# A change to a kernel

A Trainium2 kernel in raw Bass. Each change is traced through the code before it is run; then its result is given, and at the end why.

## The inputs

From the reference program:

~~~python
kernel_name = 'mk_sandwich_d1_jaxref_r4_3a0c24'
~~~

The reference program's inputs, by name, type and shape:

~~~text
L0_attn_x: float32 [16, 1024, 256]
L0_attn_Wq: float32 [256, 256]
L0_attn_Wk: float32 [256, 256]
L0_attn_Wv: float32 [256, 256]
L0_attn_Wo: float32 [256, 256]
L0_attn_lambda_q1: float32 [8]
L0_attn_lambda_k1: float32 [8]
L0_attn_lambda_q2: float32 [8]
L0_attn_lambda_k2: float32 [8]
L0_attn_subln_g: float32 [16]
L0_ffn_gate_w: float32 [32, 256]
L0_ffn_gate_b: float32 [32]
L0_ffn_w1: float32 [32, 257, 1024]
L0_ffn_w2: float32 [32, 1025, 256]
~~~

## The kernel

This version passes the check below. Parts that the changes do not touch are left out, as marked.

~~~python
import math
from contextlib import ExitStack
import numpy as np
import concourse.bass as bass
from concourse import mybir
F32 = mybir.dt.float32
BF16 = mybir.dt.bfloat16
ALU = mybir.AluOpType
ACT = mybir.ActivationFunctionType
AX = mybir.AxisListType
P = 128
S, D = 1024, 256
HEADS, HD = 16, 8
QKH = 2 * HEADS
VD = 2 * HD
EXPERTS, HIDDEN, TOPK = 32, 1024, 8
TILES = S // P
KC = D // P
HALF = S // 2
PARTS = 3
# ... lines 21 to 25 left out
EPS = 1e-5
THETA = 0.0001
SWAP = [i ^ 1 for i in range(32)]
def stack_loads(queue, q_scr, k_scr, first_head, q_stack, k_stack, loaded):
    heads_q = q_scr[bass.ds(first_head, QUAD)].rearrange("(pair c) r d s -> c (r d) pair s", c=2)
    heads_k = k_scr[bass.ds(first_head, QUAD)].rearrange("(pair c) r d s -> c (r d) pair s", c=2)
    for c in range(2):
        row = STACK * c
        for parts in (3, 2, 1):
            rows = parts * HD
            queue.dma_start(q_stack[row:row + rows, :, :], heads_q[c, 0:rows]).then_inc(loaded, 16)
            row += rows
        row = STACK * c
        for part, copies in enumerate((3, 2, 1)):
            for _ in range(copies):
                queue.dma_start(k_stack[row:row + HD, :, c, :],
                                heads_k[c, part * HD:(part + 1) * HD]).then_inc(loaded, 16)
                row += HD
STACK_DMAS = 2 * (3 + 6)
def clear_stacks(engine, q_stack, k_stack, v, attn_t, zeros, cleared):
    engine.memset(k_stack[:], 0.0).then_inc(cleared, 1)
    engine.memset(v[:, :, :, VD * TILES:], 1.0).then_inc(cleared, 1)
    engine.memset(attn_t[:], 0.0).then_inc(cleared, 1)
    engine.memset(zeros[:], 0.0).then_inc(cleared, 1)
    engine.wait_ge(cleared, 4)
    shifts = slice(PRODUCTS, PRODUCTS + 2 * PARTS)
    engine.memset(k_stack[PRODUCTS:PRODUCTS + PARTS, :, :, 0, :], 1.0).then_inc(cleared, 1)
    engine.memset(k_stack[shifts, :, :, 1, :], 1.0).then_inc(cleared, 1)
    engine.wait_ge(cleared, 6)
    engine.memset(k_stack[PRODUCTS:PRODUCTS + PARTS, :, :, 1, :], 0.0).then_inc(cleared, 1)
    engine.wait_ge(cleared, CLEARED)
CLEARED = 7
class Build:
    def __init__(self, nc, io, batches):
        self.nc, self.io, self.B = nc, io, batches
        def scratch(name, shape, dtype):
            return nc.dram_tensor(name, shape, dtype).ap()
        b = batches
        self.q_scr = scratch("q_parts", (b * QKH, PARTS, HD, S), BF16)
        self.k_scr = scratch("k_parts", (b * QKH, PARTS, HD, S), BF16)
        self.v_scr = scratch("v_tiles", (b * HEADS, P, VD * TILES), F32)
        self.max_scr = scratch("max_parts", (b * QKH // QUAD, PARTS, QUAD, S), BF16)
        self.attn_scr = scratch("attention", (b * D, S), F32)
        self.x1_scr = scratch("x1", (b * S, D), F32)
        self.pick_scr = scratch("picked", (b * EXPERTS, S), F32)
# ... lines 71 to 76 stand in the diff
            def sem(name):
                return ctx.enter_context(nc.semaphore("pr_" + name))
# ... lines 79 to 124 stand in the diff
                            x_loaded[u], 16)
                    for ch in range(CHUNKS):
                        scr = self.q_scr if ch < KC else self.k_scr
                        heads = P // HD
# ... lines 129 to 295 stand in the diff
        BUFS = 4
        AHEAD = 2
        GROUPS = 2 * TILES
        LAG = 2
        HEAD = 8
        HALVES = 2 * 2 * GROUPS
        SLOTS = 3
        E_BUFS = 8
        E_GROUPS = E_BUFS // 2
        TRIES = QUAD * TILES
        BLK = 32
        BLOCKS = HALF // BLK
        ROW_DMAS = 3
        loops = quads // BUFS - 1
        with ExitStack() as ctx:
            def sb(name, shape, dt=F32):
                return ctx.enter_context(nc.sbuf_tensor("at_" + name, shape, dt))
            def sem(name):
                return ctx.enter_context(nc.semaphore("at_" + name))
            q_stack, k_stack = sb("q_stack", [P, BUFS, 2, S], BF16), sb("k_stack", [P, BUFS, 2, 2, S], BF16)
            v = sb("v", [P, BUFS, 2, 2 * VD * TILES])
            e = sb("e", [P, E_BUFS, S])
            largest, largest_t = sb("largest", [P, 2, TRIES]), sb("largest_t", [P, BLK])
            zeros, negated, rest = sb("zeros", [P, BLK]), sb("negated", [P, BLK]), sb("rest", [P, BLK])
            parts = sb("parts", [P, PARTS, BLK], BF16)
# ... lines 321 to 325 left out
            sixteen_eps, minus_half = sb("sixteen_eps", [P, BLOCKS]), sb("minus_half", [P, BLOCKS])
            out = sb("out", [P, 2, HALF])
            lam_in, lam_prod = sb("lam_in", [P, 4, HD]), sb("lam_prod", [P, 2, HD])
            lam_dot, lam_exp, neg_lam = sb("lam_dot", [P, 2]), sb("lam_exp", [P, 2]), sb("neg_lam", [P, 1])
            ps_e = ctx.enter_context(nc.psum_tensor("at_ps_e", [P, SLOTS, HALF], F32))
            ps_m = ctx.enter_context(nc.psum_tensor("at_ps_m", [P, 2, S], F32))
            ps_o = ctx.enter_context(nc.psum_tensor("at_ps_o", [P, HALF], F32))
            cleared, lam_loaded, lam_dots, lam_exps = sem("cleared"), sem("lam_loaded"), sem("lam_dots"), sem("lam_exps")
            lam_done, lam_step, pool_set = sem("lam_done"), sem("lam_step"), sem("pool_set")
            stacks_loaded = [sem(f"stacks_loaded{u}") for u in range(BUFS)]
            rows_loaded = [sem(f"rows_loaded{u}") for u in range(BUFS)]
# ... lines 337 to 340 left out
            max_stored, inverse_done, attn_done, out_done = (sem("max_stored"), sem("inverse_done"), sem("attn_done"),
                                                             sem("out_done"))
            out_stored, pool_step = [sem("out_stored0"), sem("out_stored1")], sem("pool_step")
            SPLIT_STEPS, FINISH_STEPS = 4, 10
            block = ctx.enter_context(nc.Block())
            @block.sync
            def _(sp):
# ... lines 348 to 365 left out
                def store(n, u):
                    sp.wait_ge(out_done, n + 1)
                    for g in range(QUAD):
                        rows = self.attn_scr[bass.ds(2 * VD * n + VD * (g // 2), VD)]
                        sp.dma_start(rows[:, (g % 2) * HALF:(g % 2 + 1) * HALF],
                                     out[32 * g:32 * g + VD, u % 2]).then_inc(out_stored[u % 2], 16)
# ... lines 372 to 390 left out
            def _(pool):
# ... lines 392 to 395 left out
                def split(n, base):
                    pool.wait_ge(max_turned, n + 1)
                    nc.gpsimd.tensor_tensor(negated[:], zeros[:], largest_t[:], ALU.subtract).then_inc(pool_step, 1)
                    if not (isinstance(n, int) and n == 0):
                        pool.wait_ge(max_stored, 16 * (P // BLK) * n)
                    nc.gpsimd.tensor_tensor(parts[:, 0], zeros[:], largest_t[:], ALU.subtract).then_inc(pool_step, 1)
                    pool.wait_ge(pool_step, base + 2)
                    nc.gpsimd.tensor_tensor(rest[:], negated[:], parts[:, 0], ALU.subtract).then_inc(pool_step, 1)
                    pool.wait_ge(pool_step, base + 3)
                    nc.gpsimd.tensor_tensor(parts[:, 1], rest[:], zeros[:], ALU.add).then_inc(pool_step, 1)
                    pool.wait_ge(pool_step, base + 4)
                    nc.gpsimd.tensor_tensor(parts[:, 2], rest[:], parts[:, 1], ALU.subtract).then_inc(split_done, 1)
# ... lines 408 to 600 left out
        nc, io, B = self.nc, self.io, self.B
# ... lines 602 to 605 left out
        turns = B // TURN
        BANKS = TILES // 2
        SIDE = TILES // 2
# ... lines 609 to 611 left out
            def sb(name, shape, dt=F32):
                return ctx.enter_context(nc.sbuf_tensor("ro_" + name, shape, dt))
            def sem(name):
                return ctx.enter_context(nc.semaphore("ro_" + name))
            ident = sb("ident", [P, P])
            wo_in, wo = sb("wo_in", [P, KC, D]), sb("wo", [P, KC, D])
            gain, gate_w, gate_b = sb("gain", [P, 1]), sb("gate_w", [P, KC, EXPERTS]), sb("gate_b", [ROWS, 1])
            eps, minus_half, zeros = sb("eps", [P, TILES]), sb("minus_half", [P, TILES]), sb("zeros", [P, TILES])
            attn = sb("attn", [P, 2, KC, S])
            x_in = sb("x_in", [P, 2, TILES, D])
            y_stats, y_mv = sb("y_stats", [P, TILES, 6]), sb("y_mv", [P, TILES, 2])
            y_var, y_rstd = sb("y_var", [P, TILES]), sb("y_rstd", [P, TILES])
# ... lines 624 to 627 left out
            xn = sb("xn", [P, TURN, TILES, D])
            xn_t = sb("xn_t", [P, PAIR, KC, S])
# ... lines 630 to 638 left out
            const_loaded, pool_set, wo_done = sem("const_loaded"), sem("pool_set"), sem("wo_done")
            attn_loaded, x_loaded = [sem("attn_loaded0"), sem("attn_loaded1")], [sem("x_loaded0"), sem("x_loaded1")]
            y_done, y_var_done, y_rstd_done = sem("y_done"), sem("y_var_done"), sem("y_rstd_done")
            z_done, x1_done, x_var_done, x_rstd_done = sem("z_done"), sem("x1_done"), sem("x_var_done"), sem("x_rstd_done")
# ... lines 643 to 648 left out
            passed, pe_passed = sem("passed"), sem("pe_passed")
# ... lines 650 to 922 left out
    def experts(self):
        nc, io, B = self.nc, self.io, self.B
# ... lines 925 to 927 left out
        with ExitStack() as ctx:
            def sb(name, shape, dt=F32):
                return ctx.enter_context(nc.sbuf_tensor("ex_" + name, shape, dt))
            def sem(name):
                return ctx.enter_context(nc.semaphore("ex_" + name))
            ident, one_hot = sb("ident", [P, P]), sb("one_hot", [EXPERTS, EXPERTS, 32])
# ... lines 934 to 939 left out
            ps_t = ctx.enter_context(nc.psum_tensor("ex_ps_t", [P, JC, P], F32))
            ps_o = ctx.enter_context(nc.psum_tensor("ex_ps_o", [P, HALF], F32))
            const_loaded = sem("const_loaded")
            w1_loaded, w2_loaded = [sem("w1_loaded0"), sem("w1_loaded1")], [sem("w2_loaded0"), sem("w2_loaded1")]
            staged, h_done, gelu_done, t_done, t_copied = (sem("staged"), sem("h_done"), sem("gelu_done"), sem("t_done"),
                                                           sem("t_copied"))
            o_done, o_copied, stored = sem("o_done"), sem("o_copied"), [sem("stored0"), sem("stored1")]
# ... lines 947 to 991 left out
            def _(dve):
                dve.sem_inc(o_copied, 1)
                with dve.Fori(0, quads // 2) as i:
                    for u in range(2):
                        q = 2 * i + u
                        dve.wait_ge(t_done, q + 1 + 1)
                        dve.wait_ge(o_done, q + 2)
                        nc.vector.tensor_copy(hidden_t[:], ps_t[:]).then_inc(t_copied, 1)
                        dve.wait_ge(o_done, q + 1 + 2)
                        dve.wait_ge(stored[u], 64 * i + 64)
                        nc.vector.tensor_copy(out[:, u], ps_o[:, 0:D]).then_inc(o_copied, 1)
            @block.tensor
            def _(pe):
                pe.sem_inc(h_done, 2)
                pe.sem_inc(o_done, 2)
                pe.sem_inc(t_done, 1)
                pe.wait_ge(const_loaded, 64)
                with pe.Fori(0, quads // 2) as i:
                    for u in range(2):
# ... lines 1011 to 1013 left out
                        for half in range(2):
                            cols = slice(half * HALF, (half + 1) * HALF)
                            for k in range(KC + 1):
                                for j in range(4):
                                    out_j = ps_h[32 * j:32 * j + 32, cols]
                                    if k < KC:
                                        last = nc.tensor.matmul(out_j, tokens[:, u, k, j], w1[:, u, j, k, cols],
                                                                start=(k == 0), stop=False, tile_position=(0, 32 * j))
                                    else:
                                        last = nc.tensor.matmul(out_j, own[:, u, j], b1[:, cols], start=False, stop=True,
                                                                tile_position=(0, 32 * j))
                        last.then_inc(h_done, 1)
                        pe.wait_ge(gelu_done, q + 1)
                        for k in range(JC):
                            last = nc.tensor.transpose(ps_t[:, k], hidden[:, k * P:(k + 1) * P], ident[:])
                        last.then_inc(t_done, 1)
                        pe.wait_ge(t_copied, q + 1)
                        pe.wait_ge(w2_loaded[u], 64 * (i + 1))
                        pe.wait_ge(o_copied, q + 1)
                        for k in range(JC + 1):
                            for j in range(4):
                                out_j = ps_o[32 * j:32 * j + 32, 0:D]
                                if k < JC:
                                    last = nc.tensor.matmul(out_j, hidden_t[:, k, 32 * j:32 * j + 32], w2[:, u, j, k],
                                                            start=(k == 0), stop=False, tile_position=(0, 32 * j))
                                else:
                                    last = nc.tensor.matmul(out_j, own[:, u, j], b2[:], start=False, stop=True,
                                                            tile_position=(0, 32 * j))
# ... lines 1042 to 1134 stand in the diff
    b.project()
    b.attend()
    with nc.sbuf_tensor("merged_t", [P, KC, EXPERTS, 32], F32) as merged_t:
        b.merged_t = merged_t
        b.route()
        b.experts()
    b.scatter()
def constants():
    pos = np.arange(S, dtype=np.float32)[:, None]
    freq = np.float32(1.0) / np.float32(THETA) ** (np.float32(2.0) * np.arange(HD // 2, dtype=np.float32) / np.float32(HD))
    angle = (pos * freq).astype(np.float64)
    cos = np.repeat(np.cos(angle).T, 2, axis=0)
    sin = np.repeat(np.sin(angle).T, 2, axis=0)
    sin[0::2] *= -1.0
    return {
        "ident": np.eye(P, dtype=np.float32),
        "cos": np.tile(cos, (P // HD, 1)).astype(np.float32),
        "sin": np.tile(sin, (P // HD, 1)).astype(np.float32),
        "one_hot": np.repeat(np.eye(EXPERTS, dtype=np.float32)[:, :, None], 32, axis=2),
# ... lines 1154 to 1158 left out
def kernel(**inputs):
# ... lines 1160 to 1165 left out
    io = {name: nc.dram_tensor(f"in_{name}", a.shape, mybir.dt.from_np(a.dtype), kind="ExternalInput").ap()
          for name, a in arrays.items()}
    batches = arrays["x"].shape[0]
    io["out"] = nc.dram_tensor("out", (batches, S, D), F32, kind="ExternalOutput").ap()
# ... lines 1170 to 1172 left out
~~~

## The check

Each version is built for the chip and then run in the instruction-level simulator with its race detector on. The run must end, and the outputs must be finite and agree with the reference within bounds. A version can fail by a data race, a semaphore race, a deadlock, NaN or inf, wrong values, a read of memory that it has not written, or a refusal by the build. The simulator fills memory that was never written with NaN and refuses most reads of bytes that still belong to an earlier tile.

## Change 1, to the kernel above

~~~diff
--- before.py
+++ after.py
@@ -71,6 +71,9 @@
         self.o_scr = scratch("expert_out", (b * EXPERTS, D), F32)
     def project(self):
         nc, io, B = self.nc, self.io, self.B
+        CHUNKS = 2 * KC
+        RING = CHUNKS
+        pairs = B // 2
         with ExitStack() as ctx:
             def sb(name, shape, dt=F32):
                 return ctx.enter_context(nc.sbuf_tensor("pr_" + name, shape, dt))
@@ -79,46 +82,56 @@
             ident = sb("ident", [P, P])
             cos, sin = sb("cos", [P, S]), sb("sin", [P, S])
             w = sb("w", [P, KC, 3, D])
-            eps = sb("eps", [P, 1])
+            eps, minus_half, zeros = sb("eps", [P, TILES]), sb("minus_half", [P, TILES]), sb("zeros", [P, TILES])
             x_in = sb("x_in", [P, 2, TILES, D])
             stats, mean_var = sb("stats", [P, TILES, 6]), sb("mean_var", [P, TILES, 2])
-            std, rstd = sb("std", [P, TILES]), sb("rstd", [P, TILES])
+            var, rstd = sb("var", [P, TILES]), sb("rstd", [P, TILES])
+            shift, bias = sb("shift", [P, TILES]), sb("bias", [P, TILES])
             xn = sb("xn", [P, TILES, D])
             xn_t = sb("xn_t", [P, 2, KC, S])
             swapped, by_cos, by_sin = sb("swapped", [P, 2, S]), sb("by_cos", [P, 2, S]), sb("by_sin", [P, 2, S])
             rotated, rest = sb("rotated", [P, 2, S]), sb("rest", [P, 2, S])
-            parts = sb("parts", [P, 2, PARTS, S], BF16)
+            parts = sb("parts", [P, RING, PARTS, S], BF16)
             v_out = sb("v_out", [P, 2, HEADS * VD * TILES])
             ps_t = ctx.enter_context(nc.psum_tensor("pr_ps_t", [P, 2, HALF], F32))
             ps_q = ctx.enter_context(nc.psum_tensor("pr_ps_q", [P, 2, S], F32))
             ps_v = ctx.enter_context(nc.psum_tensor("pr_ps_v", [P, 2, 2 * D], F32))
-            const_loaded, eps_set = sem("const_loaded"), sem("eps_set")
+            const_loaded, pool_set = sem("const_loaded"), sem("pool_set")
             x_loaded = [sem("x_loaded0"), sem("x_loaded1")]
-            var_ready, std_ready, xn_ready = sem("var_ready"), sem("std_ready"), sem("xn_ready")
+            var_done, rstd_done, xn_ready = sem("var_done"), sem("rstd_done"), sem("xn_ready")
             t_done, t_copied = sem("t_done"), sem("t_copied")
             q_done, q_read = sem("q_done"), sem("q_read")
             v_done, v_copied = sem("v_done"), sem("v_copied")
-            swap_done, sin_done, rest_done, part3_done = (sem("swap_done"), sem("sin_done"), sem("rest_done"),
-                                                          sem("part3_done"))
-            parts_stored = [sem("parts_stored0"), sem("parts_stored1")]
+            swap_done, sin_done, add_done, rest_done = sem("swap_done"), sem("sin_done"), sem("add_done"), sem("rest_done")
+            part1_done, part2_done, part3_done = sem("part1_done"), sem("part2_done"), sem("part3_done")
+            parts_stored = [sem(f"parts_stored{j}") for j in range(RING)]
             v_stored = [sem("v_stored0"), sem("v_stored1")]
-            dve_step = sem("dve_step")
+            dve_step, pool_step, passed = sem("dve_step"), sem("pool_step"), sem("passed")
             x = io["x"].rearrange("b (t p) d -> b p t d", p=P)
-            CHUNKS = 2 * KC
             CONSTS = 6
-            passed = sem("passed")
             block = ctx.enter_context(nc.Block())
+            def batches(eng, slot, drain):
+                def pair(i, first, last):
+                    for u in range(2):
+                        for ch in range(CHUNKS):
+                            slot(2 * i + u, i, u, ch, lambda lag: not first or CHUNKS * u + ch >= lag, not last or u == 0)
+                pair(0, True, pairs == 1)
+                if pairs > 2:
+                    with eng.Fori(1, pairs - 1) as i:
+                        pair(i, False, False)
+                if pairs > 1:
+                    pair(pairs - 1, False, True)
+                drain()
             @block.sync
             def _(sp):
+                sp.dma_start(x_in[:, 0], x[0]).then_inc(x_loaded[0], 16)
                 sp.dma_start(ident[:], io["ident"]).then_inc(const_loaded, 16)
-                sp.dma_start(x_in[:, 0], x[0]).then_inc(x_loaded[0], 16)
                 for j, name in enumerate(("Wq", "Wk", "Wv")):
                     sp.dma_start(w[:, :, j, :], io[name].rearrange("(k p) n -> p k n", p=P)).then_inc(const_loaded, 16)
                 sp.dma_start(cos[:], io["cos"]).then_inc(const_loaded, 16)
                 sp.dma_start(sin[:], io["sin"]).then_inc(const_loaded, 16)
                 sp.dma_start(x_in[:, 1], x[1]).then_inc(x_loaded[1], 16)
-                def batch(i, u, more):
-                    n = 2 * i + u
+                def batch(n, u, more):
                     if more:
                         sp.wait_ge(xn_ready, n + 1)
                         sp.dma_start(x_in[:, u], x[bass.ds(n + 2, 1)].rearrange("o p t d -> (o p) t d")).then_inc(
@@ -129,167 +142,204 @@
                         sp.wait_ge(part3_done, CHUNKS * n + ch + 1 + 2)
                         dst = scr[bass.ds(n * QKH + (ch % KC) * heads, heads)]
                         for r in range(PARTS):
-                            sp.dma_start(dst[:, r], parts[:, ch % 2, r, :]).then_inc(parts_stored[ch % 2], 16)
-                    sp.wait_ge(v_copied, CHUNKS * n + TILES // 2 + 2)
+                            sp.dma_start(dst[:, r], parts[:, ch, r, :]).then_inc(parts_stored[ch], 16)
+                    sp.wait_ge(v_copied, CHUNKS * (n + 1) + 2)
                     sp.dma_start(self.v_scr[bass.ds(n * HEADS, HEADS)].rearrange("h p m -> p h m"),
                                  v_out[:, u].rearrange("p (h m) -> p h m", h=HEADS)).then_inc(v_stored[u], 16)
-                if B > 2:
-                    with sp.Fori(0, B // 2 - 1) as i:
+                if pairs > 1:
+                    with sp.Fori(0, pairs - 1) as i:
                         for u in range(2):
-                            batch(i, u, True)
+                            batch(2 * i + u, u, True)
                 for u in range(2):
-                    batch(B // 2 - 1, u, False)
+                    batch(B - 2 + u, u, False)
+                for j in range(RING):
+                    sp.wait_ge(parts_stored[j], 16 * PARTS * (B + 1))
                 for u in range(2):
-                    sp.wait_ge(parts_stored[u], 16 + 16 * PARTS * 2 * B)
-                    sp.wait_ge(v_stored[u], 16 + 16 * (B // 2))
+                    sp.wait_ge(v_stored[u], 16 * (pairs + 1))
             @block.gpsimd
             def _(pool):
-                nc.gpsimd.memset(eps[:], EPS).then_inc(eps_set, 1)
+                nc.gpsimd.memset(eps[:], EPS).then_inc(pool_set, 1)
+                nc.gpsimd.memset(minus_half[:], -0.5).then_inc(pool_set, 1)
+                nc.gpsimd.memset(zeros[:], 0.0).then_inc(pool_set, 1)
+                pool.wait_ge(pool_set, 3)
                 pool.sem_inc(sin_done, 2)
                 pool.sem_inc(part3_done, 2)
+                def scale(m):
+                    pool.wait_ge(var_done, m + 1)
+                    nc.gpsimd.tensor_tensor(var[:], mean_var[:, :, 1], eps[:], ALU.add).then_inc(pool_step, 1)
+                    pool.wait_ge(pool_step, 3 * m + 1)
+                    if not (isinstance(m, int) and m == 0):
+                        pool.wait_ge(xn_ready, m)
+                    nc.gpsimd.tensor_tensor(rstd[:], var[:], minus_half[:], ALU.pow).then_inc(pool_step, 1)
+                    pool.wait_ge(pool_step, 3 * m + 2)
+                    nc.gpsimd.tensor_tensor(shift[:], mean_var[:, :, 0], rstd[:], ALU.mult).then_inc(pool_step, 1)
+                    pool.wait_ge(pool_step, 3 * m + 3)
+                    nc.gpsimd.tensor_tensor(bias[:], zeros[:], shift[:], ALU.subtract).then_inc(rstd_done, 1)
+                def third_part(c, ch):
+                    pool.wait_ge(part2_done, c + 1)
+                    nc.gpsimd.tensor_tensor(parts[:, ch, 2], rest[:, ch % 2], parts[:, ch, 1], ALU.subtract).then_inc(
+                        part3_done, 1)
+                def slot(n, i, u, ch, has, more):
+                    c = CHUNKS * n + ch
+                    if ch == 1 and more:
+                        scale(n + 1)
+                    pool.wait_ge(swap_done, c + 1)
+                    pool.wait_ge(add_done, c - 1 + 2)
+                    nc.gpsimd.tensor_tensor(by_sin[:, ch % 2], swapped[:, ch % 2], sin[:], ALU.mult).then_inc(sin_done, 1)
+                    if has(3):
+                        third_part(c - 3, (ch - 3) % RING)
+                def drain():
+                    for c in range(CHUNKS * B - 3, CHUNKS * B):
+                        third_part(c, c % RING)
+                scale(0)
                 pool.wait_ge(const_loaded, 16 * CONSTS)
-                def times_sin(n, ch):
-                    c = CHUNKS * n + ch
-                    pool.wait_ge(swap_done, c + 1)
-                    pool.wait_ge(rest_done, c - 1 + 2)
-                    nc.gpsimd.tensor_tensor(by_sin[:, ch % 2], swapped[:, ch % 2], sin[:], ALU.mult).then_inc(sin_done, 1)
-                def third_part(n, ch):
-                    c = CHUNKS * n + ch
-                    pool.wait_ge(rest_done, c + 1 + 2)
-                    nc.gpsimd.tensor_tensor(parts[:, ch % 2, 2], rest[:, ch % 2], parts[:, ch % 2, 1],
-                                            ALU.subtract).then_inc(part3_done, 1)
-                with pool.Fori(0, B) as n:
-                    for ch in range(0, CHUNKS, 2):
-                        for j in range(2):
-                            times_sin(n, ch + j)
-                        for j in range(2):
-                            third_part(n, ch + j)
+                batches(pool, slot, drain)
             @block.scalar
             def _(act):
-                act.wait_ge(eps_set, 1)
                 act.sem_inc(t_copied, 2)
                 act.sem_inc(v_copied, 2)
                 for u in range(2):
                     act.sem_inc(v_stored[u], 16)
-                with act.Fori(0, B // 2) as i:
-                    for u in range(2):
-                        n = 2 * i + u
-                        act.wait_ge(var_ready, n + 1)
-                        nc.scalar.activation(std[:], mean_var[:, :, 1], ACT.Sqrt, bias=eps[:]).then_inc(std_ready, 1)
-                        act.wait_ge(v_done, 4 * (n - 1) + 8)
-                        for j in range(4):
-                            act.wait_ge(t_done, 4 * n + j + 1 + 1)
-                            nc.scalar.copy(xn_t[:, u, j % KC, (j // KC) * HALF:(j // KC + 1) * HALF],
-                                           ps_t[:, j % 2]).then_inc(t_copied, 1)
+                for j in range(RING):
+                    act.sem_inc(parts_stored[j], 16 * PARTS)
+                def normalise(m, u):
+                    act.wait_ge(rstd_done, m + 1)
+                    if not (isinstance(m, int) and m == 0):
+                        act.wait_ge(t_done, TILES // 2 * m)
+                    for t in range(TILES):
+                        last = nc.scalar.activation(xn[:, t], x_in[:, u, t], ACT.Identity, bias=bias[:, t:t + 1],
+                                                    scale=rstd[:, t:t + 1])
+                    last.then_inc(xn_ready, 1)
+                def copy_transposed(m, u, j):
+                    if j == 0:
+                        act.wait_ge(v_done, CHUNKS * (m - 1) + 8)
+                    act.wait_ge(t_done, 4 * m + j + 1)
+                    nc.scalar.copy(xn_t[:, u, j % KC, (j // KC) * HALF:(j // KC + 1) * HALF], ps_t[:, j % 2]).then_inc(
+                        t_copied, 1)
+                def first_part(c, n, ch):
+                    act.wait_ge(add_done, c + 1 + 2)
+                    act.wait_ge(parts_stored[ch], 16 * PARTS * (n + 1))
+                    nc.scalar.copy(parts[:, ch, 0], rotated[:, ch % 2]).then_inc(part1_done, 1)
+                def second_part(c, ch):
+                    act.wait_ge(rest_done, c + 1 + 2)
+                    nc.scalar.copy(parts[:, ch, 1], rest[:, ch % 2]).then_inc(part2_done, 1)
+                def slot(n, i, u, ch, has, more):
+                    c = CHUNKS * n + ch
+                    if has(1):
+                        first_part(c - 1, n if ch else n - 1, (ch - 1) % RING)
+                    if has(2):
+                        second_part(c - 2, (ch - 2) % RING)
+                    if ch == 2 and more:
+                        for j in range(2):
+                            copy_transposed(n + 1, 1 - u, j)
+                    if ch == 0:
                         act.wait_ge(v_stored[u], 16 * i + 16)
-                        v_view = v_out[:, u].rearrange("p (m k) -> p k m", k=TILES)
-                        for pr in range(TILES // 2):
-                            act.wait_ge(v_done, 4 * n + pr + 1 + 8)
-                            nc.scalar.copy(v_view[:, 2 * pr:2 * pr + 2, :],
-                                           ps_v[:, pr % 2].rearrange("p (k m) -> p k m", k=2)).then_inc(v_copied, 1)
+                    act.wait_ge(v_done, CHUNKS * n + ch + 1 + 8)
+                    v_view = v_out[:, u].rearrange("p (m k) -> p k m", k=TILES)
+                    nc.scalar.copy(v_view[:, 2 * ch:2 * ch + 2, :],
+                                   ps_v[:, ch % 2].rearrange("p (k m) -> p k m", k=2)).then_inc(v_copied, 1)
+                    if ch == 1 and more:
+                        normalise(n + 1, 1 - u)
+                    if ch == 2 and more:
+                        for j in range(2, 4):
+                            copy_transposed(n + 1, 1 - u, j)
+                def drain():
+                    c = CHUNKS * B
+                    first_part(c - 1, B - 1, (c - 1) % RING)
+                    second_part(c - 2, (c - 2) % RING)
+                    second_part(c - 1, (c - 1) % RING)
+                normalise(0, 0)
+                for j in range(4):
+                    copy_transposed(0, 0, j)
+                batches(act, slot, drain)
             @block.vector
             def _(dve):
                 dve.sem_inc(q_read, 2)
+                dve.sem_inc(add_done, 2)
                 dve.sem_inc(rest_done, 2)
-                for u in range(2):
-                    dve.sem_inc(parts_stored[u], 16)
-                dve.wait_ge(const_loaded, 16 * CONSTS)
-                def norm(i, u, steps):
-                    n = 2 * i + u
+                def statistics(m, i, u):
                     dve.wait_ge(x_loaded[u], 16 * (i + 1))
                     for t in range(TILES):
                         last = nc.vector.bn_stats(stats[:, t], x_in[:, u, t])
                     last.then_inc(dve_step, 1)
-                    dve.wait_ge(dve_step, steps + 1)
+                    dve.wait_ge(dve_step, m + 1)
+                    if not (isinstance(m, int) and m == 0):
+                        dve.wait_ge(rstd_done, m)
                     dve.sem_inc(passed, 1)
                     for t in range(TILES):
                         last = nc.vector.bn_aggr(mean_var[:, t], stats[:, t])
-                    last.then_inc(var_ready, 1)
-                    dve.wait_ge(std_ready, n + 1)
-                    nc.vector.reciprocal(rstd[:], std[:]).then_inc(dve_step, 1)
-                    dve.wait_ge(dve_step, steps + 2)
-                    dve.wait_ge(t_done, 4 * n + 1)
-                    for t in range(TILES):
-                        last = nc.vector.tensor_scalar(xn[:, t], x_in[:, u, t], mean_var[:, t, 0:1], rstd[:, t:t + 1],
-                                                       ALU.subtract, ALU.mult)
-                    last.then_inc(xn_ready, 1)
-                def swap(n, ch):
+                    last.then_inc(var_done, 1)
+                def add(c, ch):
+                    dve.wait_ge(sin_done, c + 1 + 2)
+                    dve.wait_ge(q_read, c + 1 + 2)
+                    dve.wait_ge(rest_done, c - 1 + 2)
+                    nc.vector.tensor_tensor(rotated[:, ch % 2], by_cos[:, ch % 2], by_sin[:, ch % 2], ALU.add).then_inc(
+                        add_done, 1)
+                def leave_out(c, ch):
+                    dve.wait_ge(part1_done, c + 1)
+                    dve.wait_ge(part3_done, c - 1 + 2)
+                    nc.vector.tensor_tensor(rest[:, ch % 2], rotated[:, ch % 2], parts[:, ch, 0], ALU.subtract).then_inc(
+                        rest_done, 1)
+                def slot(n, i, u, ch, has, more):
                     c = CHUNKS * n + ch
                     dve.wait_ge(q_done, c + 1)
                     dve.wait_ge(sin_done, c - 1 + 2)
                     dve.sem_inc(passed, 1)
                     nc.vector.stream_shuffle(swapped[:, ch % 2], ps_q[:, ch % 2], mask=SWAP).then_inc(swap_done, 1)
+                    dve.wait_ge(add_done, c - 1 + 2)
                     nc.vector.tensor_tensor(by_cos[:, ch % 2], ps_q[:, ch % 2], cos[:], ALU.mult).then_inc(q_read, 1)
-                def split(n, ch, k, steps):
-                    b, c = ch % 2, CHUNKS * n + ch
-                    dve.wait_ge(sin_done, c + 1 + 2)
-                    dve.wait_ge(q_read, c + 1 + 2)
-                    dve.wait_ge(part3_done, c - 1 + 2)
-                    nc.vector.tensor_tensor(rotated[:, b], by_cos[:, b], by_sin[:, b], ALU.add).then_inc(dve_step, 1)
-                    dve.wait_ge(dve_step, steps + 1)
-                    dve.wait_ge(parts_stored[b], 16 * PARTS * k + 16)
-                    nc.vector.tensor_copy(parts[:, b, 0], rotated[:, b]).then_inc(dve_step, 1)
-                    dve.wait_ge(dve_step, steps + 2)
-                    nc.vector.tensor_tensor(rest[:, b], rotated[:, b], parts[:, b, 0], ALU.subtract).then_inc(
-                        dve_step, 1)
-                    dve.wait_ge(dve_step, steps + 3)
-                    nc.vector.tensor_copy(parts[:, b, 1], rest[:, b]).then_inc(rest_done, 1)
-                NORM_STEPS, SPLIT_STEPS = 2, 3
-                STEPS = NORM_STEPS + CHUNKS * SPLIT_STEPS
-                def batch(i, u, more):
-                    n = 2 * i + u
-                    base = NORM_STEPS + n * STEPS
-                    for ch in range(0, CHUNKS, 2):
-                        for j in range(2):
-                            swap(n, ch + j)
-                        for j in range(2):
-                            split(n, ch + j, 2 * n + ch // 2, base)
-                            base = base + SPLIT_STEPS
-                        if ch == 0 and more:
-                            norm(i + u, 1 - u, base)
-                            base = base + NORM_STEPS
-                norm(0, 0, 0)
-                if B > 2:
-                    with dve.Fori(0, B // 2 - 1) as i:
-                        for u in range(2):
-                            batch(i, u, True)
-                batch(B // 2 - 1, 0, True)
-                batch(B // 2 - 1, 1, False)
+                    if has(1):
+                        add(c - 1, (ch - 1) % RING)
+                    if has(2):
+                        leave_out(c - 2, (ch - 2) % RING)
+                    if ch == 0 and more:
+                        statistics(n + 1, i + u, 1 - u)
+                def drain():
+                    c = CHUNKS * B
+                    add(c - 1, (c - 1) % RING)
+                    leave_out(c - 2, (c - 2) % RING)
+                    leave_out(c - 1, (c - 1) % RING)
+                statistics(0, 0, 0)
+                dve.wait_ge(const_loaded, 16 * CONSTS)
+                batches(dve, slot, drain)
             @block.tensor
             def _(pe):
-                pe.sem_inc(t_done, 1)
                 pe.sem_inc(v_done, 8)
                 pe.wait_ge(const_loaded, 16 * CONSTS)
-                with pe.Fori(0, B // 2) as i:
-                    for u in range(2):
-                        n = 2 * i + u
-                        pe.wait_ge(xn_ready, n + 1)
-                        for j in range(4):
-                            pe.wait_ge(t_copied, 4 * n + j - 1 + 2)
-                            for t in range(4):
-                                last = nc.tensor.transpose(ps_t[:, j % 2, t * P:(t + 1) * P],
-                                                           xn[:, 4 * (j // KC) + t, (j % KC) * P:(j % KC + 1) * P],
-                                                           ident[:])
-                            last.then_inc(t_done, 1)
-                        pe.wait_ge(t_copied, 4 * n + 4 + 2)
-                        for ch in range(CHUNKS):
-                            pe.wait_ge(q_read, CHUNKS * n + ch - 1 + 2)
-                            cols = slice((ch % KC) * P, (ch % KC + 1) * P)
-                            for half in range(2):
-                                for k in range(KC):
-                                    last = nc.tensor.matmul(
-                                        ps_q[:, ch % 2, half * HALF:(half + 1) * HALF], w[:, k, ch // KC, cols],
-                                        xn_t[:, u, k, half * HALF:(half + 1) * HALF], start=(k == 0), stop=(k == KC - 1))
-                            last.then_inc(q_done, 1)
-                        for pr in range(TILES // 2):
-                            pe.wait_ge(v_copied, 4 * n + pr - 1 + 2)
-                            for j in range(2):
-                                t = 2 * pr + j
-                                for k in range(KC):
-                                    last = nc.tensor.matmul(
-                                        ps_v[:, pr % 2, j * D:(j + 1) * D], xn_t[:, u, k, t * P:(t + 1) * P],
-                                        w[:, k, 2, :], start=(k == 0), stop=(k == KC - 1))
-                            last.then_inc(v_done, 1)
+                def transposes(m, banks):
+                    pe.wait_ge(xn_ready, m + 1)
+                    for j in banks:
+                        pe.wait_ge(t_copied, 4 * m + j - 1 + 2)
+                        for t in range(4):
+                            last = nc.tensor.transpose(ps_t[:, j % 2, t * P:(t + 1) * P],
+                                                       xn[:, 4 * (j // KC) + t, (j % KC) * P:(j % KC + 1) * P], ident[:])
+                        last.then_inc(t_done, 1)
+                def slot(n, i, u, ch, has, more):
+                    c = CHUNKS * n + ch
+                    if ch == 0:
+                        pe.wait_ge(t_copied, 4 * (n + 1) + 2)
+                    pe.wait_ge(q_read, c - 1 + 2)
+                    cols = slice((ch % KC) * P, (ch % KC + 1) * P)
+                    for half in range(2):
+                        for k in range(KC):
+                            last = nc.tensor.matmul(
+                                ps_q[:, ch % 2, half * HALF:(half + 1) * HALF], w[:, k, ch // KC, cols],
+                                xn_t[:, u, k, half * HALF:(half + 1) * HALF], start=(k == 0), stop=(k == KC - 1))
+                    last.then_inc(q_done, 1)
+                    if ch == 2 and more:
+                        transposes(n + 1, (0, 1))
+                    pe.wait_ge(v_copied, c - 1 + 2)
+                    for j in range(2):
+                        t = 2 * ch + j
+                        for k in range(KC):
+                            last = nc.tensor.matmul(
+                                ps_v[:, ch % 2, j * D:(j + 1) * D], xn_t[:, u, k, t * P:(t + 1) * P], w[:, k, 2, :],
+                                start=(k == 0), stop=(k == KC - 1))
+                    last.then_inc(v_done, 1)
+                    if ch == 2 and more:
+                        transposes(n + 1, (2, 3))
+                transposes(0, range(4))
+                batches(pe, slot, lambda: None)
     def attend(self):
         nc, io, B = self.nc, self.io, self.B
         quads = B * QKH // QUAD
@@ -1042,93 +1092,132 @@
                         last.then_inc(o_done, 1)
     def scatter(self):
         nc, io, B = self.nc, self.io, self.B
+        BUFS = 4
+        SIDE = TILES // 2
         with ExitStack() as ctx:
             def sb(name, shape, dt=F32):
                 return ctx.enter_context(nc.sbuf_tensor("sc_" + name, shape, dt))
             def sem(name):
                 return ctx.enter_context(nc.semaphore("sc_" + name))
-            eps = sb("eps", [P, 1])
-            picked, expert_out = sb("picked", [EXPERTS, 2, S]), sb("expert_out", [EXPERTS, 2, D])
-            x1 = sb("x1", [P, 2, TILES, D])
+            eps, minus_half, zeros = sb("eps", [P, TILES]), sb("minus_half", [P, TILES]), sb("zeros", [P, TILES])
+            picked, expert_out = sb("picked", [P, BUFS, S]), sb("expert_out", [P, BUFS, D])
+            x1 = sb("x1", [P, BUFS, TILES, D])
             stats, mean_var = sb("stats", [P, TILES, 6]), sb("mean_var", [P, TILES, 2])
-            std, rstd = sb("std", [P, TILES]), sb("rstd", [P, TILES])
-            z, out = sb("z", [P, 2, TILES, D]), sb("out", [P, 2, TILES, D])
+            var, rstd = sb("var", [P, TILES]), sb("rstd", [P, TILES])
+            shift, bias = sb("shift", [P, TILES]), sb("bias", [P, TILES])
+            out = sb("out", [P, BUFS, TILES, D])
             ps = ctx.enter_context(nc.psum_tensor("sc_ps", [P, 2, TILES, D], F32))
-            eps_set = sem("eps_set")
-            loaded = [sem("loaded0"), sem("loaded1")]
-            y_done, y_var, y_std, z_done, out_done = (sem("y_done"), sem("y_var"), sem("y_std"), sem("z_done"),
-                                                      sem("out_done"))
-            stored, dve_step = [sem("stored0"), sem("stored1")], sem("dve_step")
+            pool_set, cleared = sem("pool_set"), sem("cleared")
+            loaded = [sem(f"loaded{u}") for u in range(BUFS)]
+            y_done, var_done, rstd_done, z_done, out_done = (sem("y_done"), sem("var_done"), sem("rstd_done"),
+                                                             sem("z_done"), [sem("out_done0"), sem("out_done1")])
+            stored = [sem(f"stored{u}") for u in range(BUFS)]
+            dve_step, pool_step, passed = sem("dve_step"), sem("pool_step"), sem("passed")
             dst = io["out"].rearrange("b (t p) d -> b p t d", p=P)
-            passed = sem("passed")
+            turns = B // BUFS
             block = ctx.enter_context(nc.Block())
             @block.sync
             def _(sp):
-                with sp.Fori(0, B // 2) as i:
-                    for u in range(2):
-                        n = 2 * i + u
-                        sp.wait_ge(out_done, n - 1 + 2)
-                        sp.dma_start(picked[:, u], self.pick_scr[bass.ds(n * EXPERTS, EXPERTS)]).then_inc(loaded[u], 16)
-                        sp.dma_start(expert_out[:, u], self.o_scr[bass.ds(n * EXPERTS, EXPERTS)]).then_inc(loaded[u], 16)
-                        sp.dma_start(x1[:, u], self.x1_scr[bass.ds(n * S, S)].rearrange("(t p) d -> p t d", p=P)).then_inc(
-                            loaded[u], 16)
+                def load(n, u):
+                    sp.dma_start(picked[0:EXPERTS, u], self.pick_scr[bass.ds(n * EXPERTS, EXPERTS)]).then_inc(loaded[u], 16)
+                    sp.dma_start(expert_out[0:EXPERTS, u], self.o_scr[bass.ds(n * EXPERTS, EXPERTS)]).then_inc(loaded[u], 16)
+                    sp.dma_start(x1[:, u], self.x1_scr[bass.ds(n * S, S)].rearrange("(t p) d -> p t d", p=P)).then_inc(
+                        loaded[u], 16)
+                def store(n, u):
+                    for side in range(2):
+                        sp.wait_ge(out_done[side], n + 1)
+                    sp.dma_start(dst[bass.ds(n, 1)].rearrange("o p t d -> (o p) t d"), out[:, u]).then_inc(stored[u], 16)
+                sp.wait_ge(cleared, 2)
+                for u in range(BUFS):
+                    load(u, u)
+                if turns > 1:
+                    with sp.Fori(0, turns - 1) as i:
+                        for u in range(BUFS):
+                            store(BUFS * i + u, u)
+                            load(BUFS * (i + 1) + u, u)
+                for u in range(BUFS):
+                    store(B - BUFS + u, u)
+                for u in range(BUFS):
+                    sp.wait_ge(stored[u], 16 * (turns + 1))
             @block.gpsimd
             def _(pool):
-                nc.gpsimd.memset(eps[:], EPS).then_inc(eps_set, 1)
-                pool.sem_inc(out_done, 2)
-                with pool.Fori(0, B // 2) as i:
-                    for u in range(2):
-                        n = 2 * i + u
-                        pool.wait_ge(z_done, n + 1 + 2)
-                        pool.wait_ge(stored[u], 16 * i + 16)
-                        nc.gpsimd.tensor_tensor(out[:, u].rearrange("p t d -> p (t d)"), z[:, u].rearrange("p t d -> p (t d)"),
-                                                x1[:, u].rearrange("p t d -> p (t d)"), ALU.add).then_inc(out_done, 1)
+                nc.gpsimd.memset(expert_out[:], 0.0).then_inc(cleared, 1)
+                nc.gpsimd.memset(eps[:], EPS).then_inc(pool_set, 1)
+                nc.gpsimd.memset(minus_half[:], -0.5).then_inc(pool_set, 1)
+                nc.gpsimd.memset(zeros[:], 0.0).then_inc(pool_set, 1)
+                pool.wait_ge(pool_set, 3)
+                def scale(n):
+                    pool.wait_ge(var_done, n + 1)
+                    nc.gpsimd.tensor_tensor(var[:], mean_var[:, :, 1], eps[:], ALU.add).then_inc(pool_step, 1)
+                    pool.wait_ge(pool_step, 3 * n + 1)
+                    nc.gpsimd.tensor_tensor(rstd[:], var[:], minus_half[:], ALU.pow).then_inc(pool_step, 1)
+                    pool.wait_ge(pool_step, 3 * n + 2)
+                    nc.gpsimd.tensor_tensor(shift[:], mean_var[:, :, 0], rstd[:], ALU.mult).then_inc(pool_step, 1)
+                    pool.wait_ge(pool_step, 3 * n + 3)
+                    nc.gpsimd.tensor_tensor(bias[:], zeros[:], shift[:], ALU.subtract).then_inc(rstd_done, 1)
+                with pool.Fori(0, turns) as i:
+                    for u in range(BUFS):
+                        n = BUFS * i + u
+                        scale(n)
+                        pool.wait_ge(z_done, 2 * n + 1 + 4)
+                        nc.gpsimd.tensor_tensor(out[:, u, 0:SIDE], out[:, u, 0:SIDE], x1[:, u, 0:SIDE], ALU.add).then_inc(
+                            out_done[0], 1)
             @block.scalar
             def _(act):
-                act.wait_ge(eps_set, 1)
-                for u in range(2):
+                act.sem_inc(z_done, 4)
+                for u in range(BUFS):
                     act.sem_inc(stored[u], 16)
-                with act.Fori(0, B // 2) as i:
-                    for u in range(2):
-                        n = 2 * i + u
-                        act.wait_ge(y_var, n + 1)
-                        nc.scalar.activation(std[:], mean_var[:, :, 1], ACT.Sqrt, bias=eps[:]).then_inc(y_std, 1)
-                        act.wait_ge(out_done, n + 1 + 2)
-                        act.dma_start(dst[bass.ds(n, 1)].rearrange("o p t d -> (o p) t d"), out[:, u]).then_inc(stored[u], 16)
-                for u in range(2):
-                    act.wait_ge(stored[u], 16 * (B // 2) + 16)
+                with act.Fori(0, turns) as i:
+                    for u in range(BUFS):
+                        n = BUFS * i + u
+                        act.wait_ge(rstd_done, n + 1)
+                        act.wait_ge(stored[u], 16 * i + 16)
+                        for side in range(2):
+                            for t in range(side * SIDE, (side + 1) * SIDE):
+                                last = nc.scalar.activation(out[:, u, t], ps[:, u % 2, t], ACT.Identity,
+                                                            bias=bias[:, t:t + 1], scale=rstd[:, t:t + 1])
+                            last.then_inc(z_done, 1)
             @block.vector
             def _(dve):
-                dve.sem_inc(z_done, 2)
-                with dve.Fori(0, B // 2) as i:
-                    for u in range(2):
-                        n = 2 * i + u
-                        for t in range(TILES):
-                            dve.wait_ge(y_done, TILES * n + t + 2 - t % 2)
-                            last = nc.vector.bn_stats(stats[:, t], ps[:, u, t])
-                        last.then_inc(dve_step, 1)
-                        dve.wait_ge(dve_step, 2 * n + 1)
-                        dve.sem_inc(passed, 1)
-                        for t in range(TILES):
-                            last = nc.vector.bn_aggr(mean_var[:, t], stats[:, t])
-                        last.then_inc(y_var, 1)
-                        dve.wait_ge(y_std, n + 1)
-                        nc.vector.reciprocal(rstd[:], std[:]).then_inc(dve_step, 1)
-                        dve.wait_ge(dve_step, 2 * n + 2)
-                        dve.wait_ge(out_done, n - 1 + 2)
-                        for t in range(TILES):
-                            last = nc.vector.tensor_scalar(z[:, u, t], ps[:, u, t], mean_var[:, t, 0:1], rstd[:, t:t + 1],
-                                                           ALU.subtract, ALU.mult)
-                        last.then_inc(z_done, 1)
+                nc.vector.memset(picked[:], 0.0).then_inc(cleared, 1)
+                def statistics(n, u):
+                    if not (isinstance(n, int) and n == 0):
+                        dve.wait_ge(var_done, n)
+                    for t in range(TILES):
+                        dve.wait_ge(y_done, TILES * n + t + 2 - t % 2)
+                        last = nc.vector.bn_stats(stats[:, t], ps[:, u % 2, t])
+                    last.then_inc(dve_step, 1)
+                    dve.wait_ge(dve_step, n + 1)
+                    if not (isinstance(n, int) and n == 0):
+                        dve.wait_ge(z_done, 2 * n + 4)
+                    dve.sem_inc(passed, 1)
+                    for t in range(TILES):
+                        last = nc.vector.bn_aggr(mean_var[:, t], stats[:, t])
+                    last.then_inc(var_done, 1)
+                def residual(n, u):
+                    dve.wait_ge(z_done, 2 * n + 2 + 4)
+                    nc.vector.tensor_tensor(out[:, u, SIDE:], out[:, u, SIDE:], x1[:, u, SIDE:], ALU.add).then_inc(out_done[1], 1)
+                statistics(0, 0)
+                if turns > 1:
+                    with dve.Fori(0, turns - 1) as i:
+                        for u in range(BUFS):
+                            n = BUFS * i + u
+                            statistics(n + 1, u + 1)
+                            residual(n, u)
+                for u in range(BUFS):
+                    n = B - BUFS + u
+                    if u + 1 < BUFS:
+                        statistics(n + 1, u + 1)
+                    residual(n, u)
             @block.tensor
             def _(pe):
-                with pe.Fori(0, B // 2) as i:
-                    for u in range(2):
-                        n = 2 * i + u
+                with pe.Fori(0, turns) as i:
+                    for u in range(BUFS):
+                        n = BUFS * i + u
                         pe.wait_ge(loaded[u], 48 * (i + 1))
-                        pe.wait_ge(z_done, n - 1 + 2)
+                        pe.wait_ge(z_done, 2 * (n - 1) + 4)
                         for t in range(TILES):
-                            nc.tensor.matmul(ps[:, u, t], picked[:, u, t * P:(t + 1) * P], expert_out[:, u],
+                            nc.tensor.matmul(ps[:, u % 2, t], picked[:, u, t * P:(t + 1) * P], expert_out[:, u],
                                              start=True, stop=True).then_inc(y_done, 1)
 def build(nc, io, batches):
     b = Build(nc, io, batches)
~~~

### Trace

1. Hunks, in order.
 - project, head: CHUNKS, RING=4, pairs.
 - project, buffers: `parts` goes to 4 slots. `minus_half`, `zeros`, `var`, `shift`, `bias` are new. Semaphores `add_done`, `part1_done`, `part2_done`, `rstd_done` and `var_done` are new, and `parts_stored` goes from two to four.
 - `batches()` peels the first and last pair.
 - SP stores from `parts[:, ch]`. Pool gets `scale` and a third part at lag 3. ACT gets normalise, transposed copies, first and second parts and v copies. DVE gets statistics, shuffle, add (lag 1) and leave_out (lag 2). PE interleaves q, v and the next batch's transposes.
 - scatter: BUFS=4, `picked` and `expert_out` on 128 partitions, in-place `out`, SP stores, `z_done` counts two per batch.

2. Space. The large project buffers are cos/sin 8192, w 6144, x_in 16384, xn 8192, xn_t 16384, swapped/by_cos/by_sin 24576, rotated/rest 16384, parts 24576 and v_out 16384, about 138 KB with the small ones. PSUM is 2+4+2 = 8 banks. Scatter holds 16384+4096+32768+32768, and its PSUM is 2·8·256·4 = 16 KiB, exactly 8 banks. All fit.

3. Peeling. The tuple ends the lambda at `>= lag`, and `not last or u == 0` is `more`. With pairs=1, 2 or above, every batch is visited once. `has(3)` is false only for c=0,1,2, and the pool drain does the last three chunks. ACT drain does first(C-1), second(C-2), second(C-1). DVE drain does add(C-1), leave_out(C-2), leave_out(C-1). No chunk is dropped or doubled.

4. DVE slot c, two-slot buffers. Shuffle waits `sin_done` c+1: start 2 plus c-1 products, so c-2 has left `swapped`. by_cos waits `add_done` c+1, so add(c-2) is finished. add(c-1) waits `rest_done` c, meaning leave_outs through c-3, and `rotated` slot (c-1)%2 was last used by c-3. ACT also read that one, but leave_out(c-3) waited `part1_done`. leave_out(c-2) waits `part3_done` c-1, thirds through c-4, which is the old tenant of that `rest` slot; second_part(c-4) came before it through `part2_done`. Its read of `rotated` is ordered through ACT, which waited `add_done`.

5. Can these lags lock? Take c=5. DVE's add(4) needs by_sin(4), in pool slot 4, which follows third_part(0) of slot 3. That needs second_part(0), ACT slot 2, which needs leave_out(0), DVE slot 2. leave_out(3) in DVE slot 5 needs first_part(3), ACT slot 4, and third_part(1), pool slot 4. third_part(1) needs second_part(1) in ACT slot 3. Everything points to an earlier slot, or to an earlier instruction of the same slot.

6. `parts_stored[ch]`: ACT seeds 48, each batch adds three 16s, and batch n waits 48(n+1): n=0 48, n=1 96. First_part guards the whole slot, because the second and third parts follow it by semaphores. SP's store of chunk c-4 needs third_part(c-4) at pool slot c-1, before ACT's slot c+1 asks for it. The final wait 48(B+1) matches. All three DMAs are counted in full, as the Trainium skill's DMA page requires.

7. Statistics. At n=0, batch 1 waits `x_loaded[1]` 16; at n=1, batch 2 waits `x_loaded[0]` 32. Is `stats` rewritten over a pending bn_aggr(m-1)? No explicit wait precedes the bn_stats. However, slot ch=0 of batch m-1 first waits `q_done` 4(m-1)+1, whose matmul used xn_t of m-1, derived through rstd from `var_done` m. That closes it. `mean_var` is guarded by `rstd_done` m, after pool's last read.

8. Pool scale(m): three `pool_step` increments, waits 3m+1, 3m+2, 3m+3. `xn_ready` m frees rstd and bias, and ordering bias(m-1) frees shift. Its place at ch=1 needs statistics(n+1) at DVE slot ch=0, which needs by_sin only of the preceding chunk. No cycle. The x_in load for n+1 was issued in SP's batch n-1, after stores ending with chunk 4n-5, whose third part is in pool slot 4n-2. That is early enough.

9. Transposes. The seed of `t_done` is removed, and the waits now are 4m and 4m+j+1, consistent with zero. ACT normalise(n+1) comes after its v copy at ch=1; PE transposes(n+1,(0,1)) at ch=2 wait `xn_ready` n+2. Bank j%2 waits `t_copied` 4m+j+1, so copies through 4m+j-2 are done. ACT copies j=0,1 before its v copy; PE then does v and transposes 2,3, which need those copies. The two orders agree. xn_t reuse waits `v_done` 4(m-1)+8, all v matmuls through batch m-2, and the q ones precede them; the tensor page says MATMULs complete in program order.

10. ps_q, ps_v and v_out: PE waits `q_read` c+1 (by_cos of c-2) and `v_copied` c+1 (copy c-2). The ACT copy waits `v_done` c+9 = 8+c+1. ps_v slots are one bank each and ps_q slots two, so neighbours never share a bank. v_out waits 16i+16 on its own semaphore; the store waits `v_copied` 4(n+1)+2.

11. Scatter start. Matmul now reads 128 rows. Who writes rows 32–127? The `picked` memset on DVE and the `expert_out` memset on Pool; SP waits `cleared` 2 before loading rows 0–31, and PE waits `loaded[u]` 48(i+1). Initialised and ordered, contributing zero products.

12. Scatter trips. PE n waits `z_done` 2n+2: n=0 gives 2, n=2 gives 6 = 4 plus batch 0's two. ps slot u%2 is then free, and DVE's bn_stats of n-2 preceded ACT through rstd. bn_stats waits for both tiles of a bank (t=0 and t=1 wait 8n+2). bn_aggr(n) waits `z_done` 2n+4, ACT done with n-1, so pool's overwrite of rstd and bias follows safely. statistics(n+1) ahead of residual(n) needs ACT n and PE's matmuls of n+1, which need neither residual(n) nor pool's add of n. Tail: statistics(B-4) comes from the last loop trip, or from statistics(0,0) if turns=1.

13. In-place `out`. Pool's half waits 2n+5, ACT's first half; DVE's half waits 2n+6. The halves are disjoint. ACT rewrites slot u at i after `stored[u]` 16i+16. x1, `picked` and `expert_out` reload only after both `out_done` reach n+1, which follows PE through `y_done`. Loads reach pool and DVE through PE.

14. Legality and values. GpSimd touches no PSUM; DVE has one PSUM input in every instruction. ACT reads [P,1] bias and scale, giving x·rstd − mean·rstd, the same normalisation. Pool's ALU.pow on fp32 SBUF is not denied by the Trainium skill; other uses in this kernel are in left-out lines. `turns = B // 4` needs B divisible by 4. B is 16 by the printed input shape; route already divides B by `TURN`, whose value is left out.

15. Weighing. No count, order or lifetime failed. The riskiest access is bn_stats over `stats` in project, closed by `dve.wait_ge(q_done, c + 1)` through the chain of step 7. What remains is the acceptance of pow. The forecast is that the version passes.

Verdict before the run: it passes the check (chance of passing: 85 in 100).

### Result

The version passed the check.

## Why change 1 passed

A near version failed with a semaphore race:

~~~text
SemaphoreRace: Pool (I-11028) increments semaphore 215:sc_out_done from 2 to 3 and is not ordered after SP (I-11804)'s wait for it >= 2, which can be met by DVE (I-11234) (incremented it to 2) and also by this update: on hardware the wait may pass after either.
~~~

From that version to this one:

~~~diff
--- before.py
+++ after.py
@@ -1111,5 +1111,5 @@
             loaded = [sem(f"loaded{u}") for u in range(BUFS)]
             y_done, var_done, rstd_done, z_done, out_done = (sem("y_done"), sem("var_done"), sem("rstd_done"),
-                                                             sem("z_done"), sem("out_done"))
+                                                             sem("z_done"), [sem("out_done0"), sem("out_done1")])
             stored = [sem(f"stored{u}") for u in range(BUFS)]
             dve_step, pool_step, passed = sem("dve_step"), sem("pool_step"), sem("passed")
@@ -1125,5 +1125,6 @@
                         loaded[u], 16)
                 def store(n, u):
-                    sp.wait_ge(out_done, 2 * (n + 1))
+                    for side in range(2):
+                        sp.wait_ge(out_done[side], n + 1)
                     sp.dma_start(dst[bass.ds(n, 1)].rearrange("o p t d -> (o p) t d"), out[:, u]).then_inc(stored[u], 16)
                 sp.wait_ge(cleared, 2)
@@ -1161,5 +1162,5 @@
                         pool.wait_ge(z_done, 2 * n + 1 + 4)
                         nc.gpsimd.tensor_tensor(out[:, u, 0:SIDE], out[:, u, 0:SIDE], x1[:, u, 0:SIDE], ALU.add).then_inc(
-                            out_done, 1)
+                            out_done[0], 1)
             @block.scalar
             def _(act):
@@ -1196,5 +1197,5 @@
                 def residual(n, u):
                     dve.wait_ge(z_done, 2 * n + 2 + 4)
-                    nc.vector.tensor_tensor(out[:, u, SIDE:], out[:, u, SIDE:], x1[:, u, SIDE:], ALU.add).then_inc(out_done, 1)
+                    nc.vector.tensor_tensor(out[:, u, SIDE:], out[:, u, SIDE:], x1[:, u, SIDE:], ALU.add).then_inc(out_done[1], 1)
                 statistics(0, 0)
                 if turns > 1:
~~~

The easiest place to break is SP's `store(n, u)` in scatter. Pool adds the residual to `out[:, u, 0:SIDE]` and DVE to `out[:, u, SIDE:]`, and nothing printed makes one wait for the other. SP must know that both halves of batch n are finished.

The near version used one `out_done` and waited for `2 * (n + 1)`. For n=0 that is 2. In the reported run DVE brought the count to 2, and Pool then raised it from 2 to 3. That is likely Pool's add of batch 1; the message does not name the batch.

The code lets Pool get there early. Its add waits for `z_done` of 7, ACT's first half of batch 1, and the chain to it needs `statistics(1, ...)`, which DVE issues ahead of `residual(0, ...)`. Two Pool increments could therefore meet the wait while DVE's half of batch 0 still lacks its residual (that order not run). On a chip the store could send the unfinished half.

The passing version gives each engine its own semaphore, and SP waits `sp.wait_ge(out_done[side], n + 1)` for both sides. Each semaphore has one incrementing engine that works in batch order, so n+1 can only mean its half of batch n. The deciding rule is the one behind the message: a wait must not be open to an increment by another engine that is ordered neither after the wait nor after the increments that the wait counted.

The trace in hindsight. The forecast was right. One clause is false as written: step 14 gives DVE one PSUM input in every instruction, while `bn_aggr` and the `tensor_tensor` of `residual`, among others, have none. No DVE instruction in the change has more than one, which is what the Trainium skill's PSUM page asks, so the forecast does not suffer. Step 13 decided it for the lines where the near version failed: it recounts 2n+5 and 2n+6 correctly and rests reuse on both `out_done` reaching n+1. It does not say why one shared count would be unsafe, and step 15 names `stats` in project as the riskiest access instead. The chain of step 7 through `q_done` does hold. Step 14 rested `ALU.pow` on GpSimd on lines not printed; the pass settles it for the build, simulator and inputs of this check, and says nothing about pow on a chip.

To carry over. When a change splits one result between two engines that run ahead of each other, check whether one engine's next-batch increment can stand in for the other's missing one in a summed wait. A semaphore per engine, each waited for, closes that.
